# A change to a kernel

A Trainium2 kernel in raw Bass. Each change is traced through the code before it is run; then its result is given, and at the end why.

## The inputs

From the reference program:

~~~python
kernel_name = 'mk_adaln_d2_jaxref_r8_a2eda2'
~~~

The reference program's inputs, by name, type and shape:

~~~text
L0_attn_tokens: float32 [32, 256, 128]
L0_attn_norm_w: float32 [128]
L0_attn_Wq: float32 [128, 1024]
L0_attn_Wkv: float32 [128, 1024]
L0_attn_Wout: float32 [512, 128]
L0_attn_q_gamma: float32 [16, 64]
L0_attn_k_gamma: float32 [8, 64]
L0_ffn_gate_w: float32 [16, 128]
L0_ffn_bias_e: float32 [16]
L0_ffn_up_w: float32 [16, 64, 128]
L0_ffn_down_w: float32 [16, 128, 64]
L0_ffn_shared_up: float32 [256, 128]
L0_ffn_shared_down: float32 [128, 256]
L0_c: float32 [32, 128]
L0_wmod: float32 [128, 768]
L1_attn_W_DQ: float32 [128, 32]
L1_attn_W_UQ: float32 [32, 128]
L1_attn_W_QR: float32 [32, 64]
L1_attn_W_DKV: float32 [128, 32]
L1_attn_W_UK: float32 [32, 128]
L1_attn_W_UV: float32 [32, 128]
L1_attn_W_KR: float32 [128, 4]
L1_attn_W_O: float32 [128, 128]
L1_ffn_w1_w: float32 [512, 128]
L1_ffn_w1_s: float32 [512]
L1_ffn_w2_w: float32 [512, 128]
L1_ffn_w2_s: float32 [512]
L1_ffn_h1_w: float32 [512, 512]
L1_ffn_h1_s: float32 [512]
L1_ffn_h2_w: float32 [512, 512]
L1_ffn_h2_s: float32 [512]
L1_ffn_w3_w: float32 [128, 512]
L1_ffn_w3_s: float32 [128]
L1_c: float32 [32, 128]
L1_wmod: float32 [128, 768]
~~~

## The kernel

This version passes the check below. Parts that the changes do not touch are left out, as marked.

~~~python
from contextlib import ExitStack
import numpy as np
import concourse.bass as bass
from concourse import mybir
F32 = mybir.dt.float32
F16 = mybir.dt.float16
I32 = mybir.dt.int32
ALU = mybir.AluOpType
ACT = mybir.ActivationFunctionType
AX = mybir.AxisListType
P = 128
B, N, D = 32, 256, 128
TT = N // P
# ... lines 14 to 29 left out
HID = 512
BANK = 512
# ... lines 32 to 39 left out
class Core:
    def __init__(self, nc, ctx):
        def sb(name, shape, dt=F32):
            return ctx.enter_context(nc.sbuf_tensor(name, shape, dt))
# ... lines 44 to 49 left out
        self.half = sb("ln_half", [P, TILES])
# ... lines 51 to 56 left out
def ln_scales(dve, c, s_ln, at, tiles):
    rs, var, tmp, half = (x[:, tiles] for x in (c.rs, c.var, c.tmp, c.half))
    dve.tensor_scalar(var, c.mv[:, tiles, 1], LN_EPS, None, ALU.add).then_inc(s_ln, 1)
# ... lines 60 to 62 left out
    dve.tensor_scalar(rs.bitcast(I32), tmp.bitcast(I32), -1.0, RSQRT_MAGIC, ALU.mult, ALU.add).then_inc(s_ln, 1)
    dve.tensor_scalar(half, var, -0.5, None, ALU.mult).then_inc(s_ln, 1)
    dve.wait_ge(s_ln, at + 4)
    for turn in range(3):
        dve.tensor_tensor(tmp, rs, rs, ALU.mult).then_inc(s_ln, 1)
        dve.wait_ge(s_ln, at + 3 * turn + 5)
        dve.tensor_tensor(tmp, tmp, half, ALU.mult).then_inc(s_ln, 1)
        dve.wait_ge(s_ln, at + 3 * turn + 6)
        dve.scalar_tensor_tensor(rs, tmp, 1.5, rs, ALU.add, ALU.mult).then_inc(s_ln, 1)
        dve.wait_ge(s_ln, at + 3 * turn + 7)
LN_STEPS = 13
def normalise(dve, c, out, tile):
    return dve.tensor_scalar(out, c.x[:, tile, :], c.mv[:, tile, 0:1], c.rs[:, tile:tile + 1],
                             ALU.subtract, ALU.mult)
ADD_STEPS = 4
def add_to_x(dve, c, s_st, n, tiles, out):
    xt = c.x[:, n * tiles:(n + 1) * tiles, :]
    dve.tensor_tensor(xt, xt, out.rearrange("p (t d) -> p t d", t=tiles), ALU.add).then_inc(s_st, 1)
# ... lines 81 to 91 left out
        last = dve.tensor_copy(c.mv[:, n * tiles:(n + 1) * tiles, :], c.agg[:, 0:tiles, :])
    last.then_inc(s_st, 1)
def setup(nc, c, ins, loads):
    with ExitStack() as ctx:
        def sb(name, shape, dt=F32):
            return ctx.enter_context(nc.sbuf_tensor(name, shape, dt))
        def sem(name):
            return ctx.enter_context(nc.semaphore("su_" + name))
# ... lines 100 to 107 left out
        s_c = [sem(f"c{l}") for l in range(2)]
        s_id, s_exp, s_sg, s_silu, s_cT, s_cTs, s_mod, s_gate = (
            sem(x) for x in ("id", "exp", "sg", "silu", "cT", "cTs", "mod", "gate"))
# ... lines 111 to 149 left out
        def _(dve):
            for l in range(2):
                dve.wait_ge(s_exp, l + 1)
                dve.tensor_scalar(sg[l][:, :], sg[l][:, :], 1.0, None, ALU.add).then_inc(s_sg, 1)
# ... lines 154 to 156 left out
                dve.tensor_tensor(sg[l][:, :], sg[l][:, :], cin[l][:, :], ALU.mult).then_inc(s_silu, 1)
# ... lines 158 to 163 left out
            dve.tensor_scalar(out[:, :, :, 1, :], got[:, :, :, 1, :], 1.0, None, ALU.add)
            dve.tensor_scalar(sgn[:, :, :, :], got[:, :, :, 2, :], 0.0, 2.0, ALU.is_ge, ALU.mult)
            dve.tensor_copy(mag[:, :, :, :], got[:, :, :, 2, :]).then_inc(s_gate, 1)
            dve.wait_ge(s_gate, 1)
            dve.scalar_tensor_tensor(mag[:, :, :, :], mag[:, :, :, :], -1.0, mag[:, :, :, :],
                                     ALU.mult, ALU.max).then_inc(s_gate, 1)
# ... lines 170 to 172 left out
            dve.scalar_tensor_tensor(out[:, :, :, 2, :], sgn[:, :, :, :], -1.0, mag[:, :, :, :],
                                     ALU.add, ALU.mult).then_inc(s_gate, 1)
# ... lines 175 to 188 left out
def attention0(nc, c, weights):
    with ExitStack() as ctx:
        def sb(name, shape, dt=F32):
            return ctx.enter_context(nc.sbuf_tensor(name, shape, dt))
        def sem(name):
            return ctx.enter_context(nc.semaphore('a_' + name))
# ... lines 195 to 200 left out
        SC = HPG * (N + P)
# ... lines 202 to 215 left out
        th = sb('th', [P, SC])
# ... lines 217 to 229 left out
        s_prep, s_gam, s_in, s_ln = (sem(x) for x in ('prep', 'gam', 'in', 'ln'))
        s_xn, s_xT, s_hT, s_hsq, s_ms, s_msv = (sem(x) for x in ('xn', 'xT', 'hT', 'hsq', 'ms', 'msv'))
        s_qk, s_sq, s_qg, s_ss, s_f, s_qn, s_hi, s_lo = (
            sem(x) for x in ('qk', 'sq', 'qg', 'ss', 'f', 'qn', 'hi', 'lo'))
        s_qt, s_qs, s_kt, s_ks = (sem(x) for x in ('qt', 'qs', 'kt', 'ks'))
        s_k2, s_v, s_va = (sem(x) for x in ('k2', 'v', 'va'))
        s_sc, s_th, s_pr, s_mk, s_pv, s_rl, s_on, s_as = (
            sem(x) for x in ('sc', 'th', 'pr', 'mk', 'pv', 'rl', 'on', 'as'))
        s_aT, s_at, s_o, s_og, s_oT, s_st = (sem(x) for x in ('aT', 'at', 'o', 'og', 'oT', 'st'))
# ... lines 239 to 300 left out
        def pe_turn_k(pe, n, t):
            pe.wait_ge(s_lo, 4 * n + t + 1)
            if n >= 2:
                pe.wait_ge(s_at, 2 * n - 3 + t)
            elif t:
                pe.wait_ge(s_va, 2 * n + 2)
            else:
                pe.wait_ge(s_qg, 6 * n + 8)
            out = pW[1 - t][:, :].bitcast(F16)
            for p in range(KH):
                last = pe.transpose(out[:, p * P:(p + 1) * P], kp[:, t, p, :], c.id16[:, :])
            last.then_inc(s_kt, 1)
        def pe_turn_q(pe, n, i):
            j, t = i // 2, i % 2
            if j == 0:
                pe.wait_ge(s_lo, 4 * n + 2 + t + 1)
                pe.wait_ge(s_ks, 2 * n + t + 1)
            elif n + 1 < B:
                pe.wait_ge(s_qg, 6 * n + 11 + t)
            elif t == 0:
                pe.wait_ge(s_qs, 4 * n + 2)
            else:
                pe.wait_ge(s_st, 4 * n - 7)
            out = pW[QT_BANK[i]][:, :].bitcast(F16)
            for h in range(KH):
                last = pe.transpose(out[:, h * P:(h + 1) * P], qp[:, t, j * KH + h, :], c.id16[:, :])
            last.then_inc(s_qt, 1)
        def pe_scores(pe, n, g):
# ... lines 329 to 334 left out
            if n or g:
                pe.wait_ge(s_th, 4 * n + g)
# ... lines 337 to 396 left out
        def _(pe):
            pe.wait_ge(s_prep, 5)
            for n in range(-3, B + 1):
# ... lines 400 to 405 left out
                if 0 <= n < B:
                    pe_turn_q(pe, n, 2)
                if 0 <= n - 1 < B:
                    pe_weighted_values(pe, n - 1, 7)
                if 0 <= n < B:
                    pe_turn_q(pe, n, 3)
# ... lines 412 to 425 left out
                if 0 <= n + 2 < B:
                    pe_project_qk(pe, n + 2, 2)
                if 0 <= n < B:
                    pe_scores(pe, n, 2)
                    pe_weighted_values(pe, n, 2)
                if 0 <= n - 1 < B:
# ... lines 432 to 451 stand in the diff
                    pe_project_qk(pe, n + 2, 3)
                    pe_project_qk(pe, n + 2, 4)
                    pe_project_qk(pe, n + 2, 5)
                if 0 <= n + 3 < B:
                    pe_transpose_x(pe, n + 3)
        def dve_ln(dve, n, step):
# ... lines 458 to 471 left out
            elif step == 2:
# ... lines 473 to 475 left out
                last = dve.tensor_scalar(ss[n % 2][:, LN:], ag[:, 0:TT, 1], LN_EPS, None, ALU.add)
# ... lines 477 to 480 left out
        def dve_normalise(dve, n):
# ... lines 482 to 486 left out
            for t in range(TT):
                tile = n * TT + t
                scale = c.rs[:, tile:tile + 1] if n < 2 else rr[:, LN + t:LN + t + 1]
                last = dve.tensor_scalar(xn[:, t, :], c.x[:, tile, :], c.mv[:, tile, 0:1], scale, ALU.subtract, ALU.mult)
            last.then_inc(s_xn, 1)
        def dve_mean_square(dve, n):
# ... lines 493 to 495 left out
            dve.tensor_scalar(ss[n % 2][:, MS:LN], pW[1][:, 0:TT], RMS_EPS, None, ALU.add).then_inc(s_msv, 1)
        def dve_gain(dve, n, m):
# ... lines 498 to 504 left out
            dve.tensor_tensor(qg[n % 2][:, t, cols], pW[BANK_OF[m]][:, :], gam[:, cols], ALU.mult).then_inc(s_qg, 1)
        def dve_sums(dve, n, t):
# ... lines 507 to 509 left out
            dve.tensor_reduce(ss[n % 2][:, t * heads:(t + 1) * heads], sq[:, :].rearrange('p (h d) -> p h d', d=DH), AX.X, ALU.add).then_inc(s_ss, 1)
        def dve_factors(dve, n, part):
            base = 9 * n
            s, r, a, b = (x[:, :] for x in (ss[n % 2], rr, t1, t2))
            if part == 0:
# ... lines 515 to 522 left out
                dve.tensor_scalar(r.bitcast(I32), s.bitcast(I32), -0.5, RSQRT_MAGIC, ALU.mult, ALU.add).then_inc(s_f, 1)
                dve.wait_ge(s_f, base + 1)
                dve.tensor_tensor(a, r, r, ALU.mult).then_inc(s_f, 1)
                dve.wait_ge(s_f, base + 2)
                dve.tensor_tensor(a, a, s, ALU.mult).then_inc(s_f, 1)
                dve.wait_ge(s_f, base + 3)
                dve.scalar_tensor_tensor(b, a, -10.0 / 3.0, a, ALU.add, ALU.mult).then_inc(s_f, 1)
            else:
                dve.wait_ge(s_f, base + 4)
                dve.scalar_tensor_tensor(r, b, 5.0, r, ALU.add, ALU.mult).then_inc(s_f, 1)
                dve.wait_ge(s_f, base + 5)
                dve.tensor_tensor(a, r, s, ALU.mult).then_inc(s_f, 1)
                dve.wait_ge(s_f, base + 6)
                dve.scalar_tensor_tensor(b, a, -0.375 * 0.0703125, r, ALU.mult, ALU.mult).then_inc(s_f, 1)
                dve.wait_ge(s_f, base + 7)
                dve.scalar_tensor_tensor(r, b, 0.5625, r, ALU.add, ALU.mult).then_inc(s_f, 1)
# ... lines 539 to 541 left out
                dve.scalar_tensor_tensor(every, rms, 1e12, every, ALU.mult, ALU.min).then_inc(s_f, 1)
        def dve_norm(dve, n, t):
# ... lines 544 to 547 left out
            dve.tensor_tensor(q, q, r, ALU.mult).then_inc(s_qn, 1)
        def dve_outputs(dve, n, p):
# ... lines 550 to 555 left out
            dve.tensor_tensor(on[p % 2][:, :, :, :], o[:, :, :, 0:DH], rl[p % 2][:, :, :].unsqueeze(3).broadcast_to((P, TT, G2, DH)), ALU.mult).then_inc(s_on, 1)
# ... lines 557 to 560 left out
        def dve_take_q(dve, n, i):
            j, t = i // 2, i % 2
            dve.wait_ge(s_qt, 4 * n + i + 1)
            if i == 0 and n >= 2:
                dve.wait_ge(s_sc, 4 * n - 4)
            out = qs[n % 2][:, j * KH:(j + 1) * KH, t * P:(t + 1) * P]
            dve.tensor_copy(out, pW[QT_BANK[i]][:, :].bitcast(F16).rearrange('p (h i) -> p h i', i=P)).then_inc(s_qs, 1)
        def dve_add(dve, n):
            dve.wait_ge(s_oT, n + 1)
            add_to_x(dve, c, s_st, n, TT, pW[2][:, 0:N])
# ... lines 571 to 573 left out
        def _(dve):
# ... lines 575 to 578 left out
            last.then_inc(s_in, 1)
            dve.wait_ge(s_in, 1)
            for t in range(2 * TT):
                last = dve.bn_aggr(ag[:, t, :], st[:, t, :])
            last.then_inc(s_in, 1)
            dve.wait_ge(s_in, 2)
            dve.tensor_copy(c.mv[:, first, :], ag[:, :, :]).then_inc(s_in, 1)
            dve.wait_ge(s_in, 3)
            ln_scales(dve, c, s_in, 3, first)
            for n in range(-3, B + 1):
# ... lines 589 to 595 left out
                if 0 <= n < B:
                    dve_take_q(dve, n, 2)
# ... lines 598 to 601 left out
                if 0 <= n < B:
                    dve_take_q(dve, n, 3)
# ... lines 604 to 633 left out
                if 0 <= n < B:
                    dve_outputs(dve, n, 3)
                if 0 <= n + 1 < B:
                    dve_lo(dve, n + 1, 1, 1)
                if 0 <= n + 2 < B:
                    dve_ln(dve, n + 2, 3)
                if 0 <= n < B:
# ... lines 641 to 650 stand in the diff
                    dve_add(dve, n - 1)
                if 0 <= n + 2 < B:
                    dve_gain(dve, n + 2, 3)
                if 0 <= n - 1 < B:
                    dve_measure(dve, n - 1, 1)
                if 0 <= n + 2 < B:
                    dve_gain(dve, n + 2, 4)
# ... lines 658 to 661 left out
            ln_scales(dve, c, s_in, 3 + LN_STEPS, slice(0, TILES))
        def act_modulate(act, n):
            act.wait_ge(s_xT, n + 1)
            if n >= 2:
                act.wait_ge(s_v, 2 * n - 2)
            act.activation(hT[n % 2][:, :], pW[1][:, 0:N], ACT.Identity, scale=c.mod[:, 0, 1, n:n + 1], bias=c.mod[:, 0, 0, n:n + 1]).then_inc(s_hT, 1)
            act.wait_ge(s_hT, n + 1)
            if n >= 1:
                act.wait_ge(s_ms, n)
            act.activation(hsq[:, :], hT[n % 2][:, :], ACT.Square).then_inc(s_hsq, 1)
# ... lines 672 to 686 left out
        def act_take_k(act, n, t):
            act.wait_ge(s_kt, 2 * n + t + 1)
            if t == 0 and n >= 2:
                act.wait_ge(s_sc, 4 * n - 4)
            act.activation(k1[n % 2][:, :, t * P:(t + 1) * P], pW[1 - t][:, :].bitcast(F16).rearrange('p (h i) -> p h i', i=P), ACT.Copy).then_inc(s_ks, 1)
        def act_gate(act, n):
            act.wait_ge(s_o, n + 1)
# ... lines 694 to 704 stand in the diff
            act.activation(pr[g % 2][:, :], th[:, :], ACT.Exp, scale=SOFTCLAMP * DH ** (-0.5)).then_inc(s_pr, 1)
        def act_take_heads(act, n, t):
            if t == 0 and n >= 1:
                act.wait_ge(s_o, n)
            act.wait_ge(s_aT, 2 * n + t + 1)
            act.activation(at[:, :, t * P:(t + 1) * P], pW[1 - t][:, :].rearrange('p (j i) -> p j i', i=P), ACT.Copy).then_inc(s_at, 1)
# ... lines 711 to 717 left out
        @block.scalar
        def _(act):
            act.wait_ge(weights.s_loaded, 16 * ATTENTION0_LOADS)
            for w in (wq, wkv):
                act.activation(w[:, :], w[:, :], ACT.Copy, scale=nw[:, 0:1]).then_inc(s_prep, 1)
            for n in range(-3, B + 1):
# ... lines 724 to 735 stand in the diff
                    act_take_values(act, n + 1, 1)
                if 0 <= n - 1 < B:
                    act_take_heads(act, n - 1, 0)
                if 0 <= n + 1 < B:
                    act_hi(act, n + 1, 0, 1)
                if 0 <= n + 2 < B:
                    act_square_qk(act, n + 2, 2)
# ... lines 743 to 751 stand in the diff
                    act_take_k(act, n + 1, 1)
# ... lines 753 to 759 stand in the diff
                    act_square_qk(act, n + 2, 5)
        def gp_mask(gp, n, g):
            gp.wait_ge(s_pr, 4 * n + g + 1)
            p = pr[g % 2]
            for part in (p[:, 0:HPG * N].rearrange('p (h i) -> p h i', i=N)[:, :, 0:P], p[:, HPG * N:].rearrange('p (h i) -> p h i', i=P)):
                last = gp.affine_select(out=part, in_=part, compare_op=ALU.is_ge, fill=0.0, base=0, pattern=[[0, HPG], [1, P]], channel_multiplier=-1)
            last.then_inc(s_mk, 1)
        def gp_sum(gp, n, p):
# ... lines 768 to 771 left out
            gp.tensor_tensor(as_[:, :, p * DH:(p + 1) * DH], o[:, :, 0, :], o[:, :, 1, :], ALU.add).then_inc(s_as, 1)
        @block.gpsimd
        def _(gp):
# ... lines 775 to 778 left out
            gp.tensor_scalar(gam[:, 0:QW], gam[:, 0:QW], 1.0, float(DH) ** 0.5, ALU.add, ALU.mult).then_inc(s_gam, 1)
            gp.tensor_scalar(gk[:, :], gk[:, :], 1.0, None, ALU.add).then_inc(s_gam, 1)
# ... lines 781 to 783 left out
            for g in range(G2):
                gp.tensor_tensor(gq[:, :, g, :], gq[:, :, g, :], gk[:, :].rearrange('p (h d) -> p h d', d=DH), ALU.mult).then_inc(s_gam, 1)
# ... lines 786 to 818 left out
def moe(nc, c, weights, ahead):
    with ExitStack() as ctx:
        def sb(name, shape, dt=F32):
            return ctx.enter_context(nc.sbuf_tensor('b_' + name, shape, dt))
        def sem(name):
            return ctx.enter_context(nc.semaphore('b_' + name))
        S2 = 2
        RUNS = B // S2
        T4, W = (S2 * TT, S2 * N)
# ... lines 828 to 837 left out
        hT = [sb(f'hT{k}', [D, W]) for k in range(2)]
# ... lines 839 to 847 left out
        cwT = [sb(f'cwT{k}', [P, W], F16) for k in range(2)]
        r, q, a = ([sb(f'{x}{k}', [P, W]) for k in range(4)] for x in ('r', 'q', 'a'))
        og = sb('og', [D, W])
        pX, pR, pD, pB = (ctx.enter_context(nc.psum_tensor('b_p' + x, [P, BANK], F32)) for x in 'XRDB')
        pU = [ctx.enter_context(nc.psum_tensor(f'b_pU{k}', [P, BANK], F32)) for k in range(2)]
        pC = [ctx.enter_context(nc.psum_tensor(f'b_pC{k}', [P, BANK], F32)) for k in range(2)]
        s_k, s_km, s_turned, s_taken, s_ln = (sem(x) for x in ('k', 'km', 'turned', 'taken', 'ln'))
        s_xn, s_xT, s_hT, s_lg, s_ex, s_rt, s_cT, s_cw = (
            sem(x) for x in ('xn', 'xT', 'hT', 'lg', 'ex', 'rt', 'cT', 'cw'))
        s_up, s_r, s_sq, s_cb, s_a, s_dn = (sem(x) for x in ('up', 'r', 'sq', 'cb', 'a', 'dn'))
        s_og, s_oT, s_st = (sem(x) for x in ('og', 'oT', 'st'))
# ... lines 859 to 870 left out
        def pe_front(pe, n):
            pe.wait_ge(s_xn, n + 1)
            if n >= 1:
                pe.wait_ge(s_hT, n)
            for t in range(T4):
                last = pe.transpose(pX[:, t * P:(t + 1) * P], xn[:, t, :], c.id32[:, :])
            last.then_inc(s_xT, 1)
# ... lines 878 to 913 left out
        def pe_back(pe, n):
# ... lines 915 to 917 left out
            for t in range(T4):
                last = pe.transpose(pB[:, t * P:(t + 1) * P], og[:, t * P:(t + 1) * P], c.id32[:, :])
            last.then_inc(s_oT, 1)
        @block.tensor
        def _(pe):
# ... lines 923 to 934 left out
            for n in range(-1, RUNS + 1):
# ... lines 936 to 949 left out
                if 0 <= n + 1 < RUNS:
                    pe_front(pe, n + 1)
# ... lines 952 to 977 left out
        def dve_scores(dve, n):
            base = RSTEPS * n
            dve.wait_ge(s_ex, n + 1)
            dve.tensor_scalar(s[:, :, :], s[:, :, :], 1.0, None, ALU.add).then_inc(s_rt, 1)
# ... lines 982 to 984 left out
            dve.tensor_tensor(sc[:, :, 0:E], s[:, :, :], bias[:, :].unsqueeze(1).broadcast_to((P, T4, E)), ALU.add).then_inc(s_rt, 1)
        def dve_groups(dve, n):
# ... lines 987 to 998 left out
            dve.tensor_tensor(gs[:, :, :], m1[:, :, :], m2[:, :, :], ALU.add).then_inc(s_rt, 1)
        def dve_group_ranks(dve, n):
# ... lines 1001 to 1007 left out
            dve.tensor_tensor(eq4[:, :, :, :], eq4[:, :, :, :], lt4[:, :, :].unsqueeze(1).broadcast_to(s4), ALU.mult).then_inc(s_rt, 1)
            dve.wait_ge(s_rt, base + 13)
            dve.tensor_tensor(gt4[:, :, :, :], gt4[:, :, :, :], eq4[:, :, :, :], ALU.add).then_inc(s_rt, 1)
            dve.wait_ge(s_rt, base + 14)
            dve.tensor_reduce(rank[:, :, 0:NG], gt4[:, :, :, :], AX.X, ALU.add).then_inc(s_rt, 1)
# ... lines 1013 to 1015 left out
            dve.scalar_tensor_tensor(every[0], of, float(TOPG), every[1], ALU.is_lt, ALU.mult).then_inc(s_rt, 1)
            dve.wait_ge(s_rt, base + 16)
            dve.tensor_scalar(mk[:, :, :], mk[:, :, :], 0.0, None, ALU.add).then_inc(s_rt, 1)
# ... lines 1019 to 1026 left out
        def dve_weights(dve, n):
            base = RSTEPS * n
            dve.wait_ge(s_rt, base + 25)
            dve.scalar_tensor_tensor(cw[:, :, :], rep[:, :, 0:E], TAKEN, s[:, :, :], ALU.is_equal, ALU.mult).then_inc(s_rt, 1)
            dve.wait_ge(s_rt, base + 26)
            dve.tensor_reduce(tot[:, :], cw[:, :, :], AX.X, ALU.add).then_inc(s_rt, 1)
            dve.wait_ge(s_rt, base + 27)
            dve.tensor_scalar(tot[:, :], tot[:, :], 1e-20, None, ALU.add).then_inc(s_rt, 1)
# ... lines 1035 to 1037 left out
            dve.scalar_tensor_tensor(cw[:, :, :], cw[:, :, :], ROUTED, tot[:, :].unsqueeze(2).broadcast_to((P, T4, E)), ALU.mult, ALU.mult).then_inc(s_rt, 1)
# ... lines 1039 to 1044 left out
        def dve_weigh(dve, n, u):
# ... lines 1046 to 1050 left out
            dve.tensor_tensor(a[(IT * n + u) % 4][:, :], q[j % 4][:, :], pC[j % 2][:, :], ALU.mult).then_inc(s_a, 1)
        def dve_add(dve, n):
            dve.wait_ge(s_oT, n + 1)
            add_to_x(dve, c, s_st, n, T4, pB[:, :])
# ... lines 1055 to 1057 left out
        def _(dve):
# ... lines 1059 to 1064 left out
            for n in range(-1, RUNS + 1):
# ... lines 1066 to 1075 left out
                if 0 <= n - 1 < RUNS:
                    dve_add(dve, n - 1)
# ... lines 1078 to 1101 left out
        def act_modulate(act, n):
            if n >= 2:
                act.wait_ge(s_up, IT * (n - 1))
            act.wait_ge(s_xT, n + 1)
            for m in range(S2):
                last = act.activation(hT[n % 2][:, m * N:(m + 1) * N], pX[:, m * N:(m + 1) * N], ACT.Identity, scale=c.mod[:, 0, 4, n * S2 + m:n * S2 + m + 1], bias=c.mod[:, 0, 3, n * S2 + m:n * S2 + m + 1])
            last.then_inc(s_hT, 1)
        def act_exp(act, n):
            act.wait_ge(s_lg, n + 1)
            if n >= 1:
                act.wait_ge(s_rt, RSTEPS * (n - 1) + 26)
            act.activation(s[:, :, :].rearrange('p t e -> p (t e)'), pR[:, 0:T4 * E], ACT.Exp, scale=-1.0).then_inc(s_ex, 1)
# ... lines 1114 to 1141 left out
        def _(act):
            for n in range(-1, RUNS + 1):
# ... lines 1144 to 1155 left out
                if 0 <= n + 1 < RUNS:
                    act_modulate(act, n + 1)
# ... lines 1158 to 1162 left out
                if 0 <= n + 1 < RUNS:
                    act_exp(act, n + 1)
# ... lines 1165 to 1210 left out
def attention1(nc, c, weights, ahead):
    with ExitStack() as ctx:
        def sb(name, shape, dt=F32):
            return ctx.enter_context(nc.sbuf_tensor('c_' + name, shape, dt))
        def sem(name):
            return ctx.enter_context(nc.semaphore('c_' + name))
# ... lines 1217 to 1232 left out
        pA, pB, pC, pD = (ctx.enter_context(nc.psum_tensor('c_p' + x, [P, BANK], F32)) for x in 'ABCD')
        s_turned, s_taken, s_wm, s_ws, s_wr, s_z, s_ln = (
            sem(x) for x in ('turned', 'taken', 'wm', 'ws', 'wr', 'z', 'ln'))
        s_xn, s_xT, s_hT, s_qk, s_ev, s_v, s_va = (sem(x) for x in ('xn', 'xT', 'hT', 'qk', 'ev', 'v', 'va'))
        s_sc, s_ex, s_cl, s_mk, s_pv, s_vu = (sem(x) for x in ('sc', 'ex', 'cl', 'mk', 'pv', 'vu'))
        s_aT, s_rl, s_nm, s_bT, s_at, s_o, s_og, s_oT, s_st = (
            sem(x) for x in ('aT', 'rl', 'nm', 'bT', 'at', 'o', 'og', 'oT', 'st'))
        block = ctx.enter_context(nc.Block())
        def pe_front(pe, n):
            pe.wait_ge(s_xn, n + 1)
            if n >= 1:
                pe.wait_ge(s_ev, 4 * n - 1)
            for t in range(TT):
                last = pe.transpose(pA[:, t * P:(t + 1) * P], xn[:, t, :], c.id32[:, :])
            last.then_inc(s_xT, 1)
        def pe_project(pe, n, g):
# ... lines 1249 to 1254 left out
            bank = (pA, pB)[g % 2]
# ... lines 1256 to 1259 left out
        def pe_values(pe, n):
            if n >= 1:
                pe.wait_ge(s_ev, 4 * n)
            for t in range(TT):
                last = pe.matmul(pB[:, t * HD:(t + 1) * HD], hT[:, t * P:(t + 1) * P], wv[:, :], start=True, stop=True)
# ... lines 1265 to 1276 left out
        def pe_weighted_values(pe, n, half):
            if half == 0:
                pe.wait_ge(s_va, n + 1)
            if n or half:
                pe.wait_ge(s_vu, 2 * n + half)
            for j in range(2):
                g = 2 * half + j
# ... lines 1284 to 1314 left out
        def _(pe):
# ... lines 1316 to 1325 left out
            for n in range(-2, B + 2):
# ... lines 1327 to 1356 left out
                if 0 <= n + 2 < B:
                    pe_front(pe, n + 2)
# ... lines 1359 to 1364 left out
        def dve_take_heads(dve, n, g):
# ... lines 1366 to 1368 left out
            dve.tensor_tensor(qk[:, g, :], (pA, pB)[g % 2][:, :], tab[:, :], ALU.mult).then_inc(s_ev, 1)
# ... lines 1370 to 1373 left out
        def dve_normalise(dve, n, t):
# ... lines 1375 to 1382 left out
            dve.tensor_tensor(an[:, t, :, :], heads[:, :, 0:DC], rl[:, t, :].unsqueeze(2).broadcast_to((P, H1, DC)), ALU.mult).then_inc(s_nm, 1)
        def dve_add(dve, n):
            dve.wait_ge(s_oT, n + 1)
            add_to_x(dve, c, s_st, n, TT, pD[:, 0:N])
# ... lines 1387 to 1389 left out
        def _(dve):
# ... lines 1391 to 1406 left out
            for n in range(-2, B + 2):
# ... lines 1408 to 1419 left out
                if 0 <= n - 2 < B:
                    dve_add(dve, n - 2)
# ... lines 1422 to 1437 left out
        def act_modulate(act, n):
            act.wait_ge(s_xT, n + 1)
            if n >= 1:
                act.wait_ge(s_qk, 4 * n)
            act.activation(hT[:, :], pA[:, 0:N], ACT.Identity, scale=c.mod[:, 1, 1, n:n + 1], bias=c.mod[:, 1, 0, n:n + 1]).then_inc(s_hT, 1)
        def act_exp(act, n, g):
            act.wait_ge(s_sc, 4 * n + g + 1)
            if n >= 1:
                act.wait_ge(s_pv, 2 * n - 2 + g // 2 + 1)
            act.activation(pr[g][:, :, :], pS[:, :, 0:N + P], ACT.Exp, scale=float(1.0 / np.sqrt(np.float32(DQ)))).then_inc(s_ex, 1)
        def act_take_values(act, n, half):
            act.wait_ge(s_pv, 2 * n + half + 1)
            if half == 0 and n >= 2:
                act.wait_ge(s_aT, 2 * n - 2)
            act.activation(vu[n % 2][:, 2 * half:2 * half + 2, :].rearrange('p g i -> p (g i)'), pC[:, :], ACT.Copy).then_inc(s_vu, 1)
# ... lines 1453 to 1457 left out
        def act_place_values(act, n):
# ... lines 1459 to 1461 left out
            act.activation(va[n % 3][:, :, :, 0:DC].rearrange('p t h d -> p (t h) d'),
                           pB[:, 0:TT * HD].rearrange('p (a d) -> p a d', d=DC), ACT.Copy).then_inc(s_va, 1)
# ... lines 1464 to 1469 left out
        def _(act):
            ahead(act)
            act.wait_ge(s_z, 1)
            for n in range(-2, B + 2):
                if 0 <= n + 1 < B:
                    act_modulate(act, n + 1)
                if 0 <= n < B:
                    act_exp(act, n, 0)
# ... lines 1478 to 1481 left out
                if 0 <= n < B:
                    act_exp(act, n, 1)
                if 0 <= n - 1 < B:
                    act_take_values(act, n - 1, 1)
                if 0 <= n < B:
                    act_exp(act, n, 2)
                    act_exp(act, n, 3)
# ... lines 1489 to 1491 left out
        def gp_mask(gp, n, g):
            gp.wait_ge(s_cl, 4 * n + g + 1)
            for at_ in (0, N):
                part = pr[g][:, :, at_:at_ + P]
                last = gp.affine_select(out=part, in_=part, compare_op=ALU.is_ge, fill=0.0, base=0, pattern=[[0, HPG], [1, P]], channel_multiplier=-1)
# ... lines 1497 to 1508 left out
def mlp_weights(nc, ctx):
    HT = HID // P
    w = Weights(nc, ctx, "d", w1=(P, HT, D), w2=(P, HT, D), h1=(P, HT, HID), h2=(P, HT, HID), w3=(P, HID),
                w1s=(P, HT), w2s=(P, HT), h1s=(P, HT), h2s=(P, HT), w3s=(D, 1))
    for key in ("w1", "w2", "h1", "h2", "w3"):
        w.tensors[key + "16"] = ctx.enter_context(nc.sbuf_tensor(f"d_{key}16", list(w[key].shape), F16))
# ... lines 1515 to 1527 left out
def mlp(nc, c, weights, s_halved, out):
    with ExitStack() as ctx:
        def sb(name, shape, dt=F32):
            return ctx.enter_context(nc.sbuf_tensor('d_' + name, shape, dt))
        def sem(name):
            return ctx.enter_context(nc.semaphore('d_' + name))
        S2 = 2
        RUNS = B // S2
        T4, W = (S2 * TT, S2 * N)
        HT = HID // P
        wave = [[(i, o) for o in range(HT) for i in range(HT) if max(i, o) == w] for w in range(HT)]
        wave[-1].sort(key=lambda x: (x[1], x[0]))
        nat = {key: weights[key + '16'] for key in ('w1', 'w2', 'h1', 'h2', 'w3')}
        w1T, w2T, w3T = (sb(x, [P, HID], F16) for x in ('w1T', 'w2T', 'w3T'))
        h1T, h2T = (sb(x, [P, HT, HID], F16) for x in ('h1T', 'h2T'))
        sc = {'w1': weights['w1s'], 'w2': weights['w2s'], 'h1': weights['h1s'], 'h2': weights['h2s']}
        sc3 = weights['w3s']
        s12, s1h = (sb('s12', [P, HT]), sb('s1h', [P, HT]))
# ... lines 1546 to 1552 stand in the diff
        pH = [ctx.enter_context(nc.psum_tensor(f'd_pH{k}', [P, BANK], F32)) for k in range(HT)]
        pA, pB, pD, pX = (ctx.enter_context(nc.psum_tensor('d_p' + x, [P, BANK], F32)) for x in 'ABDX')
        turn_banks = pH
        turns = ([(to[:, :], [nat[k][:, j, :] for j in range(HT)]) for k, to in (('w1', w1T), ('w2', w2T))]
                 + [(to[:, i, :], [nat[k][:, o, i * P:(i + 1) * P] for o in range(HT)])
                    for k, to in (('h1', h1T), ('h2', h2T)) for i in range(HT)]
# ... lines 1559 to 1565 stand in the diff
        out_dram = out.rearrange('b (t p) d -> p (b t) d', p=P)
        @block.sync
        def _(sp):
            for n in range(RUNS):
                sp.wait_ge(s_st, n + 1)
                sp.dma_start(out_dram[:, n * T4:(n + 1) * T4, :], c.x[:, n * T4:(n + 1) * T4, :]).then_inc(s_out, 16)
            sp.wait_ge(s_out, 16 * RUNS)
        def pe_front(pe, n):
            pe.wait_ge(s_xn, n + 1)
            if n >= 3:
                pe.wait_ge(s_st, n - 2)
# ... lines 1577 to 1591 stand in the diff
                if m == 0:
                    pe.wait_ge(have, 4 * n + w + 1)
                    if layer:
                        pe.wait_ge(s_g2, 4 * n + w + 1)
                    elif n >= 1:
                        pe.wait_ge(s_g3, 4 * n - 4 + w + 1)
                for part in range(2):
                    last = pe.matmul(pH[o][:, :], weights[:, i, o * P:(o + 1) * P], a[:, i, part, :], start=i == 0 and part == 0, stop=i == HT - 1 and part == 1)
                if i == HT - 1:
                    last.then_inc(done, 1)
# ... lines 1602 to 1605 left out
        def pe_out(pe, n, i):
            if i == 0:
                if n >= 1:
                    pe.wait_ge(s_og, n)
            pe.wait_ge(s_a3, 4 * n + i + 1)
            for part in range(2):
                last = pe.matmul(pD[:, :], w3T[:, i * P:(i + 1) * P], a3[:, i, part, :], start=i == 0 and part == 0, stop=i == HT - 1 and part == 1)
            if i == HT - 1:
                last.then_inc(s_o, 1)
# ... lines 1615 to 1621 left out
        def _(pe):
            pe.wait_ge(s_halved, MLP_HALVES)
            for m, (_, blocks) in enumerate(turns):
                if m >= len(turn_banks):
                    pe.wait_ge(s_taken, m - len(turn_banks) + 1)
                at = 0
                for b in blocks:
                    rows, cols = b.shape
                    last = pe.transpose(turn_banks[m % len(turn_banks)][:, :].bitcast(F16)[0:cols, at:at + rows], b, c.id16[0:rows, 0:rows])
# ... lines 1631 to 1642 stand in the diff
                    pe_back(pe, n - 1)
# ... lines 1644 to 1663 stand in the diff
            for t in range(T4):
                last = normalise(dve, c, xn[:, t, :], n * T4 + t)
            last.then_inc(s_xn, 1)
# ... lines 1667 to 1673 stand in the diff
            dve.wait_ge(mid, at)
# ... lines 1675 to 1685 stand in the diff
            if o == 0 and n >= 1:
                dve.wait_ge(reader, n if layer else 4 * n)
            split(dve, n, a[:, o, 0, :], a[:, o, 1, :], ge[o % 3][:, :], mid, 4 * n + o + 1, done)
        def dve_gated_low(dve, n, j):
            dve.wait_ge(s_uh, 4 * n + j + 1)
            dve.tensor_tensor(a1[:, j, 1, :], uf[j % 2][:, :], a1[:, j, 0, :], ALU.subtract).then_inc(s_a1, 1)
        def dve_add(dve, n):
            dve.wait_ge(s_oT, n + 1)
            xt = c.x[:, n * T4:(n + 1) * T4, :]
            dve.tensor_tensor(xt, xt, pX[:, :].rearrange('p (t d) -> p t d', t=T4), ALU.add).then_inc(s_st, 1)
# ... lines 1696 to 1700 left out
        def _(dve):
            for m, (to, blocks) in enumerate(turns):
                rows, cols = sum(b.shape[0] for b in blocks), blocks[0].shape[1]
                dve.wait_ge(s_turned, m + 1)
                dve.tensor_copy(to, turn_banks[m % len(turn_banks)][:, :].bitcast(F16)[0:cols, 0:rows]).then_inc(s_taken, 1)
            dve.wait_ge(weights.s_loaded, 16 * MLP_LOADS)
            dve.tensor_scalar(s1h[:, :], sc['w1'][:, :], 0.5, None, ALU.mult).then_inc(s_cs, 1)
            dve.wait_ge(s_cs, 1)
            dve.tensor_tensor(s12[:, :], s1h[:, :], sc['w2'][:, :], ALU.mult).then_inc(s_cs, 1)
# ... lines 1710 to 1716 stand in the diff
                    dve_split_h(dve, n + 1)
                if 0 <= n < RUNS:
# ... lines 1719 to 1724 stand in the diff
                    dve_second(dve, n, 3)
                if 0 <= n + 1 < RUNS:
                    dve_gated(dve, n + 1, 1)
                    dve_gated_low(dve, n + 1, 0)
                if 0 <= n + 2 < RUNS:
                    dve_front(dve, n + 2)
                if 0 <= n < RUNS:
                    dve_third(dve, n, 0)
                    dve_third(dve, n, 1)
                if 0 <= n + 1 < RUNS:
                    dve_gated_low(dve, n + 1, 1)
                if 0 <= n < RUNS:
# ... lines 1737 to 1744 stand in the diff
                    dve_gated_low(dve, n + 1, 2)
                    dve_gated(dve, n + 1, 3)
        def act_modulate(act, n):
            if n >= 1:
                act.wait_ge(s_hh, n)
            if n >= 1:
                act.wait_ge(s_hx, n)
            act.wait_ge(s_xT, n + 1)
            for m in range(S2):
                last = act.activation(hf[:, m * N:(m + 1) * N], pX[:, m * N:(m + 1) * N], ACT.Identity, scale=c.mod[:, 1, 4, n * S2 + m:n * S2 + m + 1], bias=c.mod[:, 1, 3, n * S2 + m:n * S2 + m + 1])
            last.then_inc(s_hf, 1)
# ... lines 1756 to 1762 left out
        def act_tanh(act, n, j):
            act.wait_ge(s_in, 4 * n + j + 1)
            if n or j:
                act.wait_ge(s_gf, 4 * n + j)
            act.activation(th[:, :], pA[:, :], ACT.Tanh, scale=s1h[:, j:j + 1]).then_inc(s_th, 1)
        def act_hi(act, n, j):
            act.wait_ge(s_uf, 4 * n + j + 1)
# ... lines 1770 to 1772 left out
            act.activation(a1[:, j, 0, :], uf[j % 2][:, :], ACT.Copy).then_inc(s_uh, 1)
        def act_gelu(act, n, layer, o):
            made, done, key = ((s_m2, s_g2, 'h1'), (s_m3, s_g3, 'h2'))[layer]
# ... lines 1776 to 1783 left out
            act.activation(ge[o % 3][:, :], pH[o][:, :], ACT.Gelu, scale=sc[key][:, o:o + 1]).then_inc(done, 1)
        def act_second(act, n, o):
            act_gelu(act, n, 0, o)
        def act_third(act, n, o):
            act_gelu(act, n, 1, o)
        @block.scalar
# ... lines 1790 to 1801 stand in the diff
                if 0 <= n + 1 < RUNS:
                    act_tanh(act, n + 1, 0)
                if 0 <= n < RUNS:
                    act_second(act, n, 3)
                if 0 <= n + 1 < RUNS:
                    act_tanh(act, n + 1, 1)
# ... lines 1808 to 1813 left out
                if 0 <= n < RUNS:
                    act_third(act, n, 2)
                if 0 <= n + 1 < RUNS:
                    act_tanh(act, n + 1, 2)
                if 0 <= n < RUNS:
                    act_third(act, n, 3)
# ... lines 1820 to 1825 stand in the diff
    with ExitStack() as ctx:
        c = Core(nc, ctx)
        w0, w1, w2 = attention0_weights(nc, ctx), moe_weights(nc, ctx), attention1_weights(nc, ctx)
        s_halved = ctx.enter_context(nc.semaphore("d_halved"))
        setup(nc, c, ins, (lambda sp: attention0_load(sp, w0, ins), lambda sp: moe_load(sp, w1, ins),
                           lambda sp: attention1_load(sp, w2, ins)))
# ... lines 1832 to 1850 left out
~~~

## The check

Each version is built for the chip and then run in the instruction-level simulator with its race detector on. The run must end, and the outputs must be finite and agree with the reference within bounds. A version can fail by a data race, a semaphore race, a deadlock, NaN or inf, wrong values, a read of memory that it has not written, or a refusal by the build. The simulator fills memory that was never written with NaN and refuses most reads of bytes that still belong to an earlier tile.

## Change 1, to the kernel above

~~~diff
--- before.py
+++ after.py
@@ -432,20 +432,20 @@
                     pe_heads_back(pe, n - 1, 1)
                 if 0 <= n < B:
                     pe_weighted_values(pe, n, 3)
+                if 0 <= n + 1 < B:
+                    pe_turn_k(pe, n + 1, 0)
                 if 0 <= n - 1 < B:
                     pe_out_project(pe, n - 1)
                 if 0 <= n + 1 < B:
-                    pe_turn_k(pe, n + 1, 0)
                     pe_turn_k(pe, n + 1, 1)
                 if 0 <= n < B:
                     pe_scores(pe, n, 3)
                     pe_weighted_values(pe, n, 4)
                 if 0 <= n + 1 < B:
                     pe_turn_q(pe, n + 1, 0)
+                    pe_turn_q(pe, n + 1, 1)
                 if 0 <= n < B:
                     pe_weighted_values(pe, n, 5)
-                if 0 <= n + 1 < B:
-                    pe_turn_q(pe, n + 1, 1)
                 if 0 <= n - 1 < B:
                     pe_out_back(pe, n - 1)
                 if 0 <= n + 2 < B:
@@ -641,10 +641,9 @@
                     dve_outputs(dve, n, 4)
                 if 0 <= n + 1 < B:
                     dve_take_q(dve, n + 1, 0)
+                    dve_take_q(dve, n + 1, 1)
                 if 0 <= n < B:
                     dve_outputs(dve, n, 5)
-                if 0 <= n + 1 < B:
-                    dve_take_q(dve, n + 1, 1)
                 if 0 <= n + 3 < B:
                     dve_normalise(dve, n + 3)
                 if 0 <= n - 1 < B:
@@ -694,11 +693,12 @@
             if n >= 1:
                 act.wait_ge(s_oT, n)
             act.activation(og[:, :], pW[2][:, 0:N], ACT.Copy, scale=c.mod[:, 0, 2, n:n + 1]).then_inc(s_og, 1)
-        def act_softmax(act, n, g):
+        def act_tanh(act, n, g):
             act.wait_ge(s_sc, 4 * n + g + 1)
             if n or g:
                 act.wait_ge(s_pr, 4 * n + g)
             act.activation(th[:, :], pS[:, :], ACT.Tanh, scale=1.0 / SOFTCLAMP).then_inc(s_th, 1)
+        def act_exp(act, n, g):
             act.wait_ge(s_th, 4 * n + g + 1)
             if n or g >= 2:
                 act.wait_ge(s_pv, 8 * n + 2 * g - 2)
@@ -724,12 +724,14 @@
                 if 0 <= n + 2 < B:
                     act_modulate(act, n + 2)
                 if 0 <= n < B:
-                    act_softmax(act, n, 0)
+                    act_tanh(act, n, 0)
+                    act_exp(act, n, 0)
                 if 0 <= n + 2 < B:
                     act_square_qk(act, n + 2, 0)
                     act_square_qk(act, n + 2, 1)
                 if 0 <= n < B:
-                    act_softmax(act, n, 1)
+                    act_tanh(act, n, 1)
+                    act_exp(act, n, 1)
                 if 0 <= n + 1 < B:
                     act_take_values(act, n + 1, 0)
                     act_hi(act, n + 1, 0, 0)
@@ -743,9 +745,11 @@
                 if 0 <= n + 1 < B:
                     act_hi(act, n + 1, 1, 0)
                 if 0 <= n < B:
-                    act_softmax(act, n, 2)
+                    act_tanh(act, n, 2)
                 if 0 <= n - 1 < B:
                     act_take_heads(act, n - 1, 1)
+                if 0 <= n < B:
+                    act_exp(act, n, 2)
                 if 0 <= n + 1 < B:
                     act_hi(act, n + 1, 1, 1)
                     act_take_k(act, n + 1, 0)
@@ -753,7 +757,8 @@
                 if 0 <= n - 1 < B:
                     act_gate(act, n - 1)
                 if 0 <= n < B:
-                    act_softmax(act, n, 3)
+                    act_tanh(act, n, 3)
+                    act_exp(act, n, 3)
                 if 0 <= n + 2 < B:
                     act_square_qk(act, n + 2, 3)
                     act_square_qk(act, n + 2, 4)
@@ -1546,7 +1551,7 @@
         gate = sb('gate', [D, B])
         xn, hf = (sb('xn', [P, T4, D]), sb('hf', [D, W]))
         hx = sb('hx', [D, 2, W], F16)
-        th, gf, uf = (sb('th', [P, W]), sb('gf', [P, W]), [sb(f'uf{k}', [P, W]) for k in range(2)])
+        th, gf, uf = (sb('th', [P, W]), [sb(f'gf{k}', [P, W]) for k in range(2)], [sb(f'uf{k}', [P, W]) for k in range(2)])
         a1, a2, a3 = (sb(x, [P, HT, 2, W], F16) for x in ('a1', 'a2', 'a3'))
         ge = [sb(f'ge{k}', [P, W]) for k in range(3)]
         og = sb('og', [D, W])
@@ -1559,7 +1564,7 @@
                  + [(w3T[:, :], [nat['w3'][:, i * P:(i + 1) * P] for i in range(HT)])])
         s_c, s_cs, s_turned, s_taken = (sem(x) for x in ('c', 'cs', 'turned', 'taken'))
         s_xn, s_xT, s_hf, s_hh, s_hx = (sem(x) for x in ('xn', 'xT', 'hf', 'hh', 'hx'))
-        s_in, s_th, s_gf, s_uf, s_uh, s_a1 = (sem(x) for x in ('in', 'th', 'gf', 'uf', 'uh', 'a1'))
+        s_in, s_ib, s_th, s_gf, s_uf, s_uh, s_a1 = (sem(x) for x in ('in', 'ib', 'th', 'gf', 'uf', 'uh', 'a1'))
         s_m2, s_g2, s_h2, s_a2, s_m3, s_g3, s_h3, s_a3 = (sem(x) for x in ('m2', 'g2', 'h2', 'a2', 'm3', 'g3', 'h3', 'a3'))
         s_o, s_og, s_oT, s_st, s_out = (sem(x) for x in ('o', 'og', 'oT', 'st', 'out'))
         block = ctx.enter_context(nc.Block())
@@ -1577,15 +1582,15 @@
             for t in range(T4):
                 last = pe.transpose(pX[:, t * P:(t + 1) * P], xn[:, t, :], c.id32[:, :])
             last.then_inc(s_xT, 1)
-        def pe_first(pe, n, j):
+        def pe_first(pe, n, j, half):
             if j == 0:
                 pe.wait_ge(s_hx, n + 1)
-            for out, w, taken in ((pA, w1T, s_gf), (pB, w2T, s_uf)):
-                if n or j:
-                    pe.wait_ge(taken, 4 * n + j)
-                for part in range(2):
-                    last = pe.matmul(out[:, :], w[:, j * P:(j + 1) * P], hx[:, part, :], start=part == 0, stop=part == 1)
-            last.then_inc(s_in, 1)
+            out, w, taken, done = ((pA, w1T, s_gf, s_in), (pB, w2T, s_uf, s_ib))[half]
+            if n or j:
+                pe.wait_ge(taken, 4 * n + j)
+            for part in range(2):
+                last = pe.matmul(out[:, :], w[:, j * P:(j + 1) * P], hx[:, part, :], start=part == 0, stop=part == 1)
+            last.then_inc(done, 1)
         def pe_hidden(pe, n, layer, w):
             weights, a, have, done = ((h1T, a1, s_a1, s_m2), (h2T, a2, s_a2, s_m3))[layer]
             for m, (i, o) in enumerate(wave[w]):
@@ -1631,12 +1636,7 @@
                     at += rows
                 last.then_inc(s_turned, 1)
             pe.wait_ge(s_taken, len(turns))
-            for n in range(-2, RUNS + 1):
-                if 0 <= n - 1 < RUNS:
-                    for i in range(HT):
-                        pe_out(pe, n - 1, i)
-                if 0 <= n + 1 < RUNS:
-                    pe_front(pe, n + 1)
+            for n in range(-3, RUNS + 1):
                 if 0 <= n < RUNS:
                     pe_second(pe, n, 2)
                 if 0 <= n - 1 < RUNS:
@@ -1644,20 +1644,35 @@
                 if 0 <= n < RUNS:
                     pe_second(pe, n, 3)
                 if 0 <= n + 1 < RUNS:
-                    pe_first(pe, n + 1, 0)
+                    pe_first(pe, n + 1, 0, 0)
                 if 0 <= n < RUNS:
                     pe_third(pe, n, 0)
+                if 0 <= n + 1 < RUNS:
+                    pe_first(pe, n + 1, 0, 1)
+                if 0 <= n < RUNS:
                     pe_third(pe, n, 1)
                 if 0 <= n + 1 < RUNS:
-                    pe_first(pe, n + 1, 1)
+                    pe_first(pe, n + 1, 1, 0)
+                    pe_first(pe, n + 1, 1, 1)
                 if 0 <= n < RUNS:
                     pe_third(pe, n, 2)
                     pe_third(pe, n, 3)
                 if 0 <= n + 1 < RUNS:
-                    pe_first(pe, n + 1, 2)
+                    pe_first(pe, n + 1, 2, 0)
                     pe_second(pe, n + 1, 0)
+                    pe_first(pe, n + 1, 2, 1)
                     pe_second(pe, n + 1, 1)
-                    pe_first(pe, n + 1, 3)
+                if 0 <= n + 2 < RUNS:
+                    pe_front(pe, n + 2)
+                if 0 <= n + 1 < RUNS:
+                    pe_first(pe, n + 1, 3, 0)
+                if 0 <= n < RUNS:
+                    pe_out(pe, n, 0)
+                if 0 <= n + 1 < RUNS:
+                    pe_first(pe, n + 1, 3, 1)
+                if 0 <= n < RUNS:
+                    for i in range(1, HT):
+                        pe_out(pe, n, i)
         def dve_front(dve, n):
             if n >= 1:
                 dve.wait_ge(s_xT, n)
@@ -1667,7 +1682,7 @@
         def dve_split_h(dve, n):
             dve.wait_ge(s_hf, n + 1)
             if n >= 1:
-                dve.wait_ge(s_in, 4 * n)
+                dve.wait_ge(s_ib, 4 * n)
             split(dve, n, hx[:, 0, :], hx[:, 1, :], hf[:, :], s_hh, n + 1, s_hx)
         def split(dve, n, hi, lo, x, mid, at, done):
             dve.tensor_copy(hi, x).then_inc(mid, 1)
@@ -1675,11 +1690,12 @@
             dve.tensor_tensor(lo, x, hi, ALU.subtract).then_inc(done, 1)
         def dve_gated(dve, n, j):
             dve.wait_ge(s_th, 4 * n + j + 1)
-            dve.scalar_tensor_tensor(gf[:, :], th[:, :], 1.0, pA[:, :], ALU.add, ALU.mult).then_inc(s_gf, 1)
+            dve.scalar_tensor_tensor(gf[j % 2][:, :], th[:, :], 1.0, pA[:, :], ALU.add, ALU.mult).then_inc(s_gf, 1)
             dve.wait_ge(s_gf, 4 * n + j + 1)
             if n or j >= 2:
                 dve.wait_ge(s_a1, 4 * n + j - 1)
-            dve.scalar_tensor_tensor(uf[j % 2][:, :], gf[:, :], s12[:, j:j + 1], pB[:, :], ALU.mult, ALU.mult).then_inc(s_uf, 1)
+            dve.wait_ge(s_ib, 4 * n + j + 1)
+            dve.scalar_tensor_tensor(uf[j % 2][:, :], gf[j % 2][:, :], s12[:, j:j + 1], pB[:, :], ALU.mult, ALU.mult).then_inc(s_uf, 1)
         def dve_parts(dve, n, layer, o):
             ready, mid, done, a, reader = ((s_g2, s_h2, s_a2, a2, s_m3), (s_g3, s_h3, s_a3, a3, s_o))[layer]
             dve.wait_ge(ready, 4 * n + o + 1)
@@ -1710,7 +1726,7 @@
             dve.wait_ge(s_cs, 2)
             dve.tensor_scalar(gate[:, :], c.mod[:, 1, 5, :], sc3[:, 0:1], None, ALU.mult).then_inc(s_c, 1)
             dve.wait_ge(s_c, 1)
-            for n in range(-2, RUNS + 1):
+            for n in range(-3, RUNS + 1):
                 if 0 <= n < RUNS:
                     dve_gated_low(dve, n, 3)
                 if 0 <= n + 1 < RUNS:
@@ -1719,6 +1735,8 @@
                     dve_second(dve, n, 0)
                     dve_second(dve, n, 1)
                     dve_second(dve, n, 2)
+                if 0 <= n - 1 < RUNS:
+                    dve_add(dve, n - 1)
                 if 0 <= n + 1 < RUNS:
                     dve_gated(dve, n + 1, 0)
                 if 0 <= n < RUNS:
@@ -1737,8 +1755,6 @@
                     dve_third(dve, n, 2)
                 if 0 <= n + 1 < RUNS:
                     dve_gated(dve, n + 1, 2)
-                if 0 <= n - 1 < RUNS:
-                    dve_add(dve, n - 1)
                 if 0 <= n < RUNS:
                     dve_third(dve, n, 3)
                 if 0 <= n + 1 < RUNS:
@@ -1790,12 +1806,9 @@
         def _(act):
             act.preload_act_table(ACT.Gelu)
             act.wait_ge(s_c, 1)
-            for n in range(-2, RUNS + 1):
+            for n in range(-3, RUNS + 1):
                 if 0 <= n < RUNS:
                     act_hi(act, n, 3)
-                if 0 <= n + 1 < RUNS:
-                    act_modulate(act, n + 1)
-                if 0 <= n < RUNS:
                     act_second(act, n, 0)
                     act_second(act, n, 1)
                     act_second(act, n, 2)
@@ -1820,6 +1833,8 @@
                 if 0 <= n + 1 < RUNS:
                     act_hi(act, n + 1, 2)
                     act_tanh(act, n + 1, 3)
+                if 0 <= n + 2 < RUNS:
+                    act_modulate(act, n + 2)
                 if 0 <= n < RUNS:
                     act_gate(act, n)
 def build(nc, ins, out):
~~~

### Trace

1. Hunks in order.
- attention0 PE: `pe_turn_k(n+1,0)` moves ahead of `pe_out_project(n-1)`, and `pe_turn_q(n+1,1)` ahead of `pe_weighted_values(n,5)`. Banks pW; semaphores s_kt, s_qt.
- attention0 DVE: `dve_take_q(n+1,1)` moves ahead of `dve_outputs(n,5)`.
- attention0 ACT: `act_softmax` is split into `act_tanh` and `act_exp`. Only for g=2 does something stand between the halves: `act_take_heads(n-1,1)`.
- mlp: gf becomes two buffers and s_ib is new. `pe_first` is split by half: pA with s_in, pB with s_ib.
- mlp PE: loop starts at -3. `pe_front(n+2)` and `pe_out(n)` now stand late in trip n; before, they were `pe_front(n+1)` and `pe_out(n-1)` at the trip's head.
- mlp DVE: split_h waits on s_ib, gated gets an s_ib wait and gf[j%2], and `dve_add(n-1)` moves earlier.
- mlp ACT: `act_modulate(n+2)` now stands just before `act_gate(n)`.

2. turn_k(n+1,0) writes pW[1]. Does it lose a wait that out_project gave? out_project(n-1) exists only for n>=1, where turn_k(n+1,0) takes the branch `pe.wait_ge(s_at, 2 * n - 3 + t)`. With n=1, turn_k(2,0) waits s_at>=1, which is take_heads(0,0), the reader of pW[1]. A middle trip n=10 waits 19 = 2*9+1, the same reader. At n=-1 and n=0 the s_qg branch applies and there is no out_project. The gate reads out_project's result from pW[2], another bank. Its body and BANK_OF are left out; the printed waits name the reader that matters.

3. turn_q(n+1,1) waits s_lo>=4(n+1)+4 and s_ks>=2(n+1)+2. Can either depend on wv(n,5), now behind it? `dve_lo(n+1,1,1)` stands after outputs(n,3) and before outputs(n,4). `act_take_k(n+1,1)` stands before gate(n-1) and exp(n,3). Neither needs wv(n,5). On DVE, take_q(n+1,1) needs only the transpose, which PE now issues ahead of wv(n,5), so both queues agree. The qs guard `s_sc, 4*n-4` on i=0 still precedes i=1.

4. Softmax split. tanh(n,g) waits `s_pr, 4*n+g`, so the previous exp has read th; exp(n,g) waits s_th. Between them for g=2, take_heads(n-1,1) waits s_aT>=2n. Could heads_back(n-1,1) need exp(n,2)? PE order is scores(n,2), wv(n,2), heads_back(n-1,1), wv(n,3), then scores(n,3). Exp's wait, s_pv >= 8n+2g-2, pairs two wv with each g, so wv(n,2) and wv(n,3) use g=1 probabilities, made by exp(n,1). take_heads(n-1,0) already stood before softmax(n,2), so the sums of n-1 were already needed at that point. No cycle shows. The body of heads_back is left out.

5. pA and pB. first(n,j,0) waits s_gf>=4n+j: the first instruction of gated has read pA, and it follows tanh through s_th. first(n,j,1) waits s_uf>=4n+j: pB has been read. The DVE reads pB only after `dve.wait_ge(s_ib, 4*n+j+1)`. For n=0,j=0 that is 1, after (0,0,1). For n=15,j=3 it is 64, the last increment. One engine increments each of s_in and s_ib.

6. gf reuse: gf[0] is rewritten at j=2. Has the uf instruction of j=0 finished reading? The write waits on tanh(2), hence on first(2,0). PE issued first(1,1) before that, with its wait s_uf>=1. The same chain crosses from j=3 of one run to j=1 of the next. Ordered. gf's new read follows `wait_ge(s_gf, 4*n+j+1)`.

7. hx: split_h(n) waits s_ib>=4n, the completion of first(n-1,3,1). first(n-1,3,0) was issued earlier, and the Trainium skill's TensorE page says matmuls start and complete in program order. All hx readers are covered.

8. pX. front(m) has no s_hf wait; is modulate(m-1) done? front(n+2) follows first(n+1,0,0), which waits s_hx>=n+2, hence split_h(n+1), hence s_hf>=n+2. For front(1) in trip -1, first(0,0,0) precedes it: covered. front(0) in trip -2 has nobody before it. front(3) in trip 1 waits s_st>=1, which is add(0); back(0) and add(0) both stand earlier in trip 1. Middle: front(12), trip 10, waits 10, and add(9) is in trip 10 before gated(11,0). The last, front(15), in trip 13, waits 13 = add(12).
back(n-1) must follow modulate(n+1). The body of pe_back is left out. The new ACT order puts modulate(n+1) before gate(n-1), and back(n-1) transposes the og which that gate writes, so any s_og wait orders it as well. The old relative order, front(n+1) then back(n-1), is the same.

9. Deadlock on mlp, steady trip n. PE: second(n,2) has gated_low(n,2) from trip n-1. back(n-1) needs gate(n-1), fed by out(n-1,3) at the end of PE trip n-1. second(n,3) needs hi(n,3), which is after gate(n-1). first(n+1,0,0) needs split_h(n+1), whose s_hf came from trip n-1. third(n,0) needs second(n,0) on DVE, which stands before add(n-1) and gated(n+1,0). gated(n+1,0) then waits s_ib from first(n+1,0,1), behind third(n,0): satisfied. first(n+1,1,*) needs gated(n+1,0) only. third(n,3) needs dve_second(n,3), next on DVE. gated(n+1,1) needs first(n+1,1,1), ahead of third(n,2).

10. second(n+1,0) now stands before first(n+1,2,1), which gated(n+1,2) needs. It waits s_a1>=4n+5 (gated_low(n+1,0)) and s_g3>=4n+1 (act third(n,0)); both precede gated(n+1,2) or the ACT's tanh(n+1,2). front(n+2) needs dve_front(n+2), before third(n,0). first(n+1,3,0) needs gated(n+1,2). out(n,0) needs a3 of third(n,0) and gate(n-1). first(n+1,3,1) needs s_uf. out(n,3) needs third(n,3), before gated(n+1,3). ACT tanh(n+1,3), modulate(n+2) with front(n+2), then gate(n): all satisfied. ACT lines between tanh(n+1,1) and third(n,2) are left out and unchanged.

11. Edges: trip -3 touches only indices <=-1, so it does nothing. At RUNS=16: out(15) in trip 15, gate(15) in trip 15, back(15) and add(15) in trip 16; s_st reaches 16 for the final DMA. dve_third's `reader` s_o>=n is out(n-1), done in trip n-1. pD: out(n,0) waits s_og>=n. The interleaved first(n+1,3,1) writes pB, leaving pD's accumulation bits alone.

12. xn: dve_front(n+2) waits s_xT>=n+2, front(n+1) in PE trip n-1. hf: modulate(n+2) waits s_hh and s_hx>=n+2, split_h(n+1) in this trip. Space: gf adds 2 KiB per partition; the printed tensors of `mlp` come to about 59 KiB with it, the whole total cannot be formed. One more semaphore is small.

13. Weighing: every moved block keeps a named wait or a chain. The riskiest access is pe_front(n+2) overwriting pX, closed by `pe.wait_ge(s_hx, n + 1)` in first(n+1,0,0) and `pe.wait_ge(s_st, n - 2)`. What remains is in left-out bodies. The forecast is that the version passes.

Verdict before the run: it passes the check (chance of passing: 88 in 100).

### Result

The version passed the check. It also gave the right result on a Trainium2 chip.

## Why change 1 passed

A near version failed with a data race:

~~~text
RaceCondition: Single-core race (core 0)
WRITE(d_gf) without proper synchronization with prior op READ(d_gf) which is DVE instruction #3463, but this WRITE is only synchronized with DVE instructions through #3462.
Prior Instruction I-27521 : DVE TensorScalarPtr wait:S[d_ib]>=1 out=[dt.float32@d_uf0_set:[[512, 128], [1, 512]]] in=[dt.float32@d_gf_set:[[512, 128], [1, 512]], dt.float32@d_s12_set:[[4, 128], [1, 1]], dt.float32@d_pB_set:[[512, 128], [1, 512]]] op0=AluOpType.mult reverse0=False op1=AluOpType.mult reverse1=False apply_transpose=False is_tensor_scalar_addr=False is_scalar_tensor_tensor=True is_tensor_tensor_scan=False negate_second_output=False  update:S[d_uf]++1
[cut]
~~~

From that version to this one:

~~~diff
--- before.py
+++ after.py
@@ -1552,5 +1552,5 @@
         xn, hf = (sb('xn', [P, T4, D]), sb('hf', [D, W]))
         hx = sb('hx', [D, 2, W], F16)
-        th, gf, uf = (sb('th', [P, W]), sb('gf', [P, W]), [sb(f'uf{k}', [P, W]) for k in range(2)])
+        th, gf, uf = (sb('th', [P, W]), [sb(f'gf{k}', [P, W]) for k in range(2)], [sb(f'uf{k}', [P, W]) for k in range(2)])
         a1, a2, a3 = (sb(x, [P, HT, 2, W], F16) for x in ('a1', 'a2', 'a3'))
         ge = [sb(f'ge{k}', [P, W]) for k in range(3)]
@@ -1691,10 +1691,10 @@
         def dve_gated(dve, n, j):
             dve.wait_ge(s_th, 4 * n + j + 1)
-            dve.scalar_tensor_tensor(gf[:, :], th[:, :], 1.0, pA[:, :], ALU.add, ALU.mult).then_inc(s_gf, 1)
+            dve.scalar_tensor_tensor(gf[j % 2][:, :], th[:, :], 1.0, pA[:, :], ALU.add, ALU.mult).then_inc(s_gf, 1)
             dve.wait_ge(s_gf, 4 * n + j + 1)
             if n or j >= 2:
                 dve.wait_ge(s_a1, 4 * n + j - 1)
             dve.wait_ge(s_ib, 4 * n + j + 1)
-            dve.scalar_tensor_tensor(uf[j % 2][:, :], gf[:, :], s12[:, j:j + 1], pB[:, :], ALU.mult, ALU.mult).then_inc(s_uf, 1)
+            dve.scalar_tensor_tensor(uf[j % 2][:, :], gf[j % 2][:, :], s12[:, j:j + 1], pB[:, :], ALU.mult, ALU.mult).then_inc(s_uf, 1)
         def dve_parts(dve, n, layer, o):
             ready, mid, done, a, reader = ((s_g2, s_h2, s_a2, a2, s_m3), (s_g3, s_h3, s_a3, a3, s_o))[layer]
~~~

Splitting `pe_first` is where this change could most easily have broken. In the old body `s_in` came after both products. `s_th` at j+1 therefore implied `pe.wait_ge(taken, 4 * n + j)` on `s_uf`, so the second DVE instruction of j - 1 had already read gf.

Now `s_in` covers only pA, and that half, for j > 0, waits only on `s_gf`, which the first DVE instruction of `dve_gated` raises. The tanh of j=1 can finish, and the gf write of j=1 can be issued, with nothing showing that the uf instruction of j=0 has completed. The message names that read: out d_uf0, in d_gf, `wait:S[d_ib]>=1`, which is n=0, j=0. The write is likely j=1 of the same run. Program order on the DVE is not taken as completion; the message says so by synchronising only through #3462.

`gf[j % 2][:, :]` removes that pair. The next write to gf[0] is at j=2. It follows `s_th` and `s_in` of `pe_first(n, 2, 0)`, which PE issues after `pe_first(n, 1, 1)` and that block's wait `s_uf >= 4 * n + 1`. `dve_gated_low(n, 0)` gives a second chain before j=2, through `s_uh`. The deciding rule, that reuse on the DVE needs synchronization covering the last read, comes from the message; the waits come from the code.

The trace in hindsight. The forecast was right. Step 6 decided it: it asked whether the uf instruction of j=0 had finished reading and closed this with "first(1,1) before that, with its wait s_uf>=1". It did not say that one gf would have raced, and step 13 ranked pX as riskier. Steps 2, 4, 8 and 10 rested partly on left-out bodies or lines (`pe_out_project`, heads_back, `pe_back`, the `act_gate` of mlp, some ACT calls). The pass settles those doubts for this run, and the chip run gave the right result.

To carry over. When one semaphore that covered two products is split into two, list every buffer whose reuse was ordered only through the later product's wait, here gf through `s_uf`. Then check that its next write still follows the last read's completion.
